# A change to a kernel

A Trainium2 kernel in raw Bass. Each change is traced through the code before it is run; then its result is given, and at the end why.

## The inputs

The reference program's inputs, by name, type and shape:

~~~text
L0_attn_a_X: float32 [8, 256, 128]
L0_attn_a_Wq: float32 [128, 256]
L0_attn_a_Wk: float32 [128, 256]
L0_attn_a_Wv: float32 [128, 256]
L0_attn_a_Wo: float32 [256, 128]
L0_attn_a_lambda_q1: float32 [16, 8]
L0_attn_a_lambda_k1: float32 [16, 8]
L0_attn_a_lambda_q2: float32 [16, 8]
L0_attn_a_lambda_k2: float32 [16, 8]
L0_attn_a_rms_scale: float32 [16]
L0_attn_b_Wq: float32 [128, 128]
L0_attn_b_Wk: float32 [128, 128]
L0_attn_b_Wv: float32 [128, 128]
L0_attn_b_Wo: float32 [128, 128]
L0_ffn_fc1_A: float32 [32, 128, 64]
L0_ffn_fc1_B: float32 [32, 64, 512]
L0_ffn_fc2_A: float32 [32, 512, 64]
L0_ffn_fc2_B: float32 [32, 64, 128]
L0_ffn_fc1_logits: float32 [32]
L0_ffn_fc2_logits: float32 [32]
~~~

## The kernel

This version passes the check below. Parts that the changes do not touch are left out, as marked.

~~~python
from contextlib import ExitStack
import numpy as np
import concourse.bass as bass
from concourse import mybir
F32 = mybir.dt.float32
BF16 = mybir.dt.bfloat16
I32 = mybir.dt.int32
ALU = mybir.AluOpType
ACT = mybir.ActivationFunctionType
AX = mybir.AxisListType.X
P = 128
SEQS, SEQ, D = 8, 256, 128
TILES = SEQS * SEQ // P
FIRST = 1
TPS = SEQ // P
HEADS, DH = 16, 8
DV = 2 * DH
MAPS = 2 * HEADS
F = 512
FCH = F // P
PRIMS, R = 32, 64
KR = PRIMS * R // P
LN_EPS = 1e-5
RMS_EPS = 1e-5
LIN_EPS = 1e-12
LAMBDA_INIT = 0.8
SCALE = float(1.0 / np.sqrt(DH))
NEG = -1e30
Q_PART = (0, 0, 1, 1, 0, 2)
K_PART = (0, 1, 0, 1, 2, 0)
TERMS = len(Q_PART)
SHIFT_ROWS = 2
SROWS = 96
XROWS = P
GMAPS = 16
GROUPS = SEQS * MAPS // GMAPS
UMAPS = 4
UNITS = SEQS * MAPS // UMAPS
UPG = GMAPS // UMAPS
UPS = MAPS // UMAPS
SLOTS = 16
BANKS_U = 3
L_SHIFT, L_EXP, L_PV, L_OT, L_VAUG = 4, 6, 7, 8, 5
L_DEN, L_DIFF, L_SQ, L_MS, L_NORM, L_OPT, L_OPROJ, L_STAT = 15, 16, 17, 18, 21, 22, 23, 23
ROOT_SEED = 0x5F3759DF
ROOT_STEPS, ROOT_FIRST = 11, 2
POINTS = 4
def live(index, count):
    return not isinstance(index, int) or 0 <= index < count
def past(value):
    return not isinstance(value, int) or value > 0
# ... lines 52 to 55 left out
def hybrid_kernel(nc, X, Wq, Wk, Wv, Wo, lq1, lk1, lq2, lk2, rms_scale, bWq, bWk, bWv, bWo,
# ... lines 57 to 59 left out
    parts_dram = nc.dram_tensor("qk_parts", (SEQS, 12, P, SEQ), BF16, kind="Internal").ap()
    with ExitStack() as ctx:
        def sb(name, shape, dt=F32):
            return ctx.enter_context(nc.sbuf_tensor(name, shape, dt))
        def sem(name):
            return ctx.enter_context(nc.semaphore(name))
        ps = ctx.enter_context(nc.psum_tensor("ps", [P, 8, 512], F32))
# ... lines 67 to 70 left out
        rstd = sb("rstd", [P, TILES])
        std = sb("std", [P, TILES])
# ... lines 73 to 76 left out
        upto = sb("upto", [P, P])
        ones = sb("ones", [P, P])
# ... lines 79 to 83 left out
        wbT = sb("wbT", [P, 4, D])
# ... lines 85 to 107 left out
        def carve(at, shape, dt=F32, parts=P):
            n = int(np.prod(shape))
            words = n if dt == F32 else n // 2
            ap = arena[0:parts, at:at + words]
            if dt != F32:
                ap = ap.bitcast(dt)
            names = "abcdef"[:len(shape)]
            if len(shape) > 1:
                ap = ap.rearrange(f"p ({' '.join(names)}) -> p {' '.join(names)}",
                                  **{k: s for k, s in zip(names[1:], shape[1:])})
            return ap, at + words
# ... lines 119 to 139 left out
        oT, at = carve(at, (TPS, 2, P))
        def q_stack(slot):
            return stack01[:, slot, 0] if slot < 2 else stack23[:, slot - 2, 0]
        def k_stack(slot):
            return stack01[:, slot, 1] if slot < 2 else stack23[:, slot - 2, 1]
# ... lines 145 to 153 left out
        tick_pool, tick_dve = sem("tick_pool"), sem("tick_dve")
# ... lines 155 to 187 left out
        def load_stack(eng, g, slot):
            half = slot % 2
            seq = (g - half) // 2 if isinstance(g, int) else g
            for t in range(TERMS):
                for side, part in ((0, Q_PART[t]), (1, K_PART[t])):
                    src = parts_dram[seq, 4 * part + 2 * side + half].rearrange("(m d) t -> d m t", d=DH)
                    dst = q_stack(slot) if side == 0 else k_stack(slot)
                    eng.dma_start(dst[DH * t:DH * (t + 1)], src).then_inc(stack_in[slot], 16)
        def carry_wait(eng, tick):
            eng.sem_inc(tick, 1)
# ... lines 198 to 212 left out
        FGROUPS = 4 + KR
        with nc.Block() as block:
            @block.sync
            def _(sp):
                sp.dma_start(xs[:, 0:4, :], x_tiles[:, 0:4, :]).then_inc(x_in[0], 16)
                for i, w in enumerate((Wq, Wk, Wv)):
                    sp.dma_start(wqkv[:, i, :], w).then_inc(w_in, 16)
                for i in range(1, 4):
                    sp.dma_start(xs[:, 4 * i:4 * i + 4, :], x_tiles[:, 4 * i:4 * i + 4, :]).then_inc(x_in[i], 16)
                for i, w in enumerate((bWq, bWk, bWv, bWo)):
                    sp.dma_start(wb_raw[:, i, :], w).then_inc(small_in, 16)
                sp.dma_start(wo_raw[:, :, :], Wo.rearrange("(c p) n -> p c n", p=P)).then_inc(small_in, 16)
                for i, w in enumerate((lq1, lk1, lq2, lk2)):
                    sp.dma_start(lam_in[:, i, :],
                                 w.rearrange("h d -> (h d)").partition_broadcast(P)).then_inc(small_in, 16)
                for i, w in enumerate((fc1_logits, fc2_logits)):
                    sp.dma_start(logits[:, i, :], w.partition_broadcast(P)).then_inc(small_in, 16)
                for i in range(P // DV):
                    sp.dma_start(rms_col[DV * i:DV * (i + 1), :],
                                 rms_scale.rearrange("(p a) -> p a", a=1)).then_inc(rms_in, 16)
                sp.dma_start(a1, fc1_A.rearrange("k d r -> d k r")).then_inc(factors_in[0], 16)
                for it in range(SEQS // 2):
                    c = KR // 4 * it
                    sp.dma_start(b1[:, c:c + KR // 4], fc1_B.rearrange("k r f -> (k r) f")
                                 .rearrange("(c p) f -> p c f", p=P)[:, c:c + KR // 4]).then_inc(factors_in[1], 16)
                    sp.dma_start(a2[:, it, :], fc2_A[:, it * P:(it + 1) * P, :].rearrange("k f r -> f k r"))\
                      .then_inc(factors_in[2], 16)
                    for u in range(2):
                        sp.wait_ge(low_done, 2 * (2 * it + u) + 2)
                        sp.dma_start(parts_dram[2 * it + u].rearrange("c p t -> p c t"),
                                     qk_parts[:, u]).then_inc(parts_out[u], 16)
                sp.dma_start(b2, fc2_B.rearrange("k r f -> (k r) f").rearrange("(c p) f -> p c f", p=P))\
                  .then_inc(factors_in[3], 16)
                for u in range(2):
                    sp.wait_ge(parts_out[u], 16 * SEQS // 2)
                sp.wait_ge(consts, 11)
                for g in range(2):
                    load_stack(sp, g, g)
            @block.gpsimd
            def _(pool):
                nc.gpsimd.memset(eps[:], LN_EPS).then_inc(eps_done, 1)
                nc.gpsimd.memset(ident[:], 0.0)
                nc.gpsimd.memset(upto[:], 1.0)
                nc.gpsimd.memset(ones[:], 1.0)
                nc.gpsimd.memset(future_bf[:], 0.0).then_inc(consts, 1)
                pool.wait_ge(consts, 1)
                nc.gpsimd.affine_select(out=ident[:], in_=ident[:], compare_op=ALU.not_equal, fill=1.0,
                                        base=0, pattern=[[-1, P]], channel_multiplier=1).then_inc(consts, 1)
                nc.gpsimd.affine_select(out=upto[:], in_=upto[:], compare_op=ALU.is_ge, fill=0.0,
                                        base=0, pattern=[[1, P]], channel_multiplier=-1).then_inc(consts, 1)
                nc.gpsimd.affine_select(out=future_bf[:], in_=future_bf[:], compare_op=ALU.is_ge, fill=NEG,
                                        base=0, pattern=[[0, UMAPS], [-1, P]],
                                        channel_multiplier=1).then_inc(consts, 1)
                pool.wait_ge(consts, 2)
                nc.gpsimd.tensor_copy(ident_bf[:], ident[:]).then_inc(consts, 1)
                nc.gpsimd.memset(values[:, :, :, DV], 1.0)
                for slot in range(2):
                    fill_stacks(pool, slot, consts, 5 + 3 * slot)
                def turn(it):
                    for u in range(2):
                        for side in range(2):
                            pool.wait_ge(mid_done, 2 * (2 * it + u) + side + 1)
                            nc.gpsimd.tensor_tensor(
                                qk_parts[:, u, 8 + 2 * side:10 + 2 * side, :].rearrange("p c t -> p (c t)"),
                                qk_rest[:, u, side, :],
                                qk_parts[:, u, 4 + 2 * side:6 + 2 * side, :].rearrange("p c t -> p (c t)"),
                                op=ALU.subtract).then_inc(low_done, 1)
                repeat(pool, SEQS // 2, turn)
# ... lines 281 to 522 left out
        S_BANK, T_BANK, O_BANK, OT_BANK, M_BANK = 0, 2, 4, 6, 7
# ... lines 524 to 541 left out
        with nc.Block() as block:
            @block.sync
            def _(sp):
                sp.wait_ge(filled_23, 6)
                load_stack(sp, 2, 2)
                load_stack(sp, 3, 3)
                def store_shift(g, slot):
                    sp.wait_ge(shift_lo, g + 1)
                    for part in range(SHIFT_ROWS):
                        sp.dma_start(q_stack(slot)[SROWS + part:SROWS + part + 1], shift[:, slot % 2, part, :])\
                          .then_inc(shift_in[slot], 16)
                store_shift(0, 0)
                with sp.Fori(0, GROUPS // 4 - 1) as it:
                    for k in range(4):
                        g = 4 * it + k
                        store_shift(g + 1, (k + 1) % 4)
                        sp.wait_ge(scoredT, BANKS_U * UPG * (g + 1))
                        load_stack(sp, 2 * (it + 1) + k // 2, k)
                for g in range(GROUPS - 4, GROUPS - 1):
                    store_shift(g + 1, (g + 1) % 4)
            @block.gpsimd
            def _(pool):
# ... lines 564 to 567 left out
                def emit(it, j):
                    n = unit(it, j, L_EXP)
                    if live(n, UNITS):
                        r = (j - L_EXP) % 2
                        for s in range(BANKS_U):
                            pool.wait_ge(exp_done, BANKS_U * n + s + 1)
                            carry_wait(pool, tick_pool)
                            if s < 2:
                                diag = probs[:, r, s, :].rearrange("p (m q) -> p m q", m=2)[:, :, 0:P]
# ... lines 577 to 582 left out
                    if (j - L_DEN) % UPS == 0 and live(b, SEQS):
# ... lines 584 to 587 left out
                        if past(b):
                            pool.wait_ge(post, FIRST + 4 * b)
                            pool.wait_ge(normed, FIRST + b)
                        nc.gpsimd.tensor_tensor(rden2, rden.rearrange("p t (h c) -> p t h c", c=2)[:, :, :, 1],
                                                lam[:].unsqueeze(1).to_broadcast([P, TPS, HEADS]),
                                                op=ALU.mult).then_inc(post, 1)
                        nc.gpsimd.tensor_tensor(o1.rearrange("p t h d -> p (t h) d"), num[:, :, 0, 0:DV],
                                                inv[:, :, 0:1].to_broadcast([P, TPS * HEADS, DV]),
                                                op=ALU.mult).then_inc(post, 1)
                    b = seq(it, j, L_DIFF)
                    if (j - L_DIFF) % UPS == 0 and live(b, SEQS):
                        v = (j - L_DIFF) // UPS % 2
                        num = o_sb[:, v].rearrange("p t (h c) d -> p (t h) c d", c=2)
                        pool.wait_ge(post, FIRST + 4 * b + 1)
                        nc.gpsimd.tensor_tensor(
                            o2.rearrange("p t h d -> p (t h) d"), num[:, :, 1, 0:DV],
                            rden2.rearrange("p t h -> p (t h)").unsqueeze(2).to_broadcast([P, TPS * HEADS, DV]),
                            op=ALU.mult).then_inc(post, 1)
                        pool.wait_ge(post, FIRST + 4 * b + 3)
                        nc.gpsimd.tensor_tensor(o1, o1, o2, op=ALU.subtract).then_inc(post, 1)
                    b = seq(it, j, L_SQ)
                    if (j - L_SQ) % UPS == 0 and live(b, SEQS):
                        pool.wait_ge(post, FIRST + 4 * b + 4)
                        if past(b):
                            pool.wait_ge(ms_raw, FIRST + b)
                        nc.gpsimd.tensor_tensor(osq, o1, o1, op=ALU.mult).then_inc(sq_done, 1)
                    b = seq(it, j, L_NORM)
                    if (j - L_NORM) % UPS == 0 and live(b, SEQS):
                        pool.wait_ge(root, FIRST + ROOT_STEPS * (b + 1))
                        if past(b):
                            pool.wait_ge(nT_done, FIRST + b)
                        nc.gpsimd.tensor_tensor(
                            o_n.rearrange("p t h d -> p (t h) d"), o1.rearrange("p t h d -> p (t h) d"),
                            mrms.unsqueeze(2).to_broadcast([P, TPS * HEADS, DV]),
                            op=ALU.mult).then_inc(normed, 1)
                turns(pool, emit)
            @block.scalar
            def _(act):
                def emit(it, j):
                    n = unit(it, j, L_EXP)
                    if live(n, UNITS):
                        r = (j - L_EXP) % 2
                        if past(n - 1):
                            act.wait_ge(pv_done, n - 1)
                        for s in range(BANKS_U):
                            act.wait_ge(scoredT, BANKS_U * n + s + 1)
                            bank = T_BANK + (j - L_EXP + s) % 2
                            nc.scalar.activation(probs[:, r, s, :], ps[:, bank, :], ACT.Exp,
                                                 scale=SCALE).then_inc(exp_done, 1)
                            g = group(it, j, L_SHIFT)
                            if s == 0 and (j - L_SHIFT) % UPG == 0 and live(g, GROUPS):
                                shift_high(it, j)
                    g = group(it, j, L_SHIFT)
                    if not live(n, UNITS) and (j - L_SHIFT) % UPG == 0 and live(g, GROUPS):
                        shift_high(it, j)
                    n = unit(it, j, L_PV)
                    if live(n, UNITS):
                        r = (j - L_PV) % 2
                        act.wait_ge(pv_done, n + 1)
                        if past(n - 1):
                            act.wait_ge(ott_done, n - 1)
                        nc.scalar.copy(ot_sb[:, r, :], ps[:, O_BANK + r, 0:SEQ]).then_inc(ot_copied, 1)
                    b = seq(it, j, L_VAUG)
                    if (j - L_VAUG) % UPS == 0 and live(b, SEQS):
                        if past(b - 1):
                            act.wait_ge(pv_done, UPS * (b - 1))
                        nc.scalar.copy(vaug[:, (j - L_VAUG) // UPS % 2].rearrange("p t h d -> p t (h d)"),
                                       values[:, bass.ds(TPS * b, TPS), :, :].rearrange("p t h d -> p t (h d)"))\
                            .then_inc(vaug_done, 1)
                    b = seq(it, j, L_OPT)
                    if (j - L_OPT) % UPS == 0 and live(b, SEQS):
                        act.wait_ge(nT_done, FIRST + b + 1)
                        nc.scalar.copy(oT.rearrange("p a b c -> p (a b c)"), ps[:, M_BANK, :])\
                            .then_inc(oT_done, 1)
                def shift_high(it, j):
                    g, k = group(it, j, L_SHIFT), (j - L_SHIFT) // UPG
                    act.wait_ge(maxT_done, g + 1)
                    if past(g - 1):
                        act.wait_ge(shift_in[(k - 2) % 4], 32 * (it + (k - 2) // 4 + 1))
                    nc.scalar.activation(shift[:, k % 2, 0, :], ps[0:GMAPS, M_BANK, 0:SEQ], ACT.Copy,
                                         scale=-1.0).then_inc(shift_hi, 1)
                turns(act, emit)
# ... lines 670 to 881 left out
        def feed_forward(tag, store):
            BT = 4
            BLOCKS = TILES // BT
# ... lines 885 to 893 left out
            with nc.Block() as block:
                @block.vector
                def _(dve):
                    dve.wait_ge(f_std, 1)
                    nc.vector.reciprocal(rstd[:], std[:]).then_inc(f_rstd, 1)
                    dve.wait_ge(f_rstd, 1)
                    def turn(it):
                        if past(it):
                            dve.wait_ge(f_xT, 2 * it)
                        for u in range(2):
                            for t in range(BT):
                                tile = BT * (2 * it + u) + t
                                last = nc.vector.tensor_scalar(xn[:, u, t, :], xs[:, tile, :],
                                                               moments[:, tile, 0:1], rstd[:, bass.ds(tile, 1)],
                                                               op0=ALU.subtract, op1=ALU.mult)
                            last.then_inc(f_xn, 1)
                        for u in range(2):
                            k = 2 * it + u
                            x4 = xs[:, bass.ds(BT * k, BT), :].rearrange("p t d -> p (t d)")
                            dve.wait_ge(f_down, k + 1)
                            nc.vector.tensor_tensor(x4, ps[:, 6 + u, :], x4, op=ALU.add).then_inc(f_res, 1)
                            if not store:
                                dve.wait_ge(f_res, k + 1)
                                token_moments(dve, tick_dve, BT * k, BT, f_st, f_mom, k)
                    repeat(dve, BLOCKS // 2, turn)
                @block.scalar
                def _(act):
                    nc.scalar.activation(std[:], moments[:, :, 1], ACT.Sqrt, bias=eps[:, 0:1]).then_inc(f_std, 1)
                    def turn(it):
                        for u in range(2):
                            act.wait_ge(f_xT, 2 * it + u + 1)
                            nc.scalar.copy(xnT[:, u, :], ps[:, u, :]).then_inc(f_xnT, 1)
                        for u in range(2):
                            k = 2 * it + u
                            if past(it):
                                act.wait_ge(f_down, 2 * it)
                            for c in range(FCH):
                                act.wait_ge(f_up, FCH * k + c + 1)
                                nc.scalar.activation(hT[:, u, c, :], ps[:, 2 + c, :],
                                                     ACT.Gelu_apprx_tanh).then_inc(f_gelu, 1)
                    repeat(act, BLOCKS // 2, turn)
                @block.tensor
                def _(pe):
                    def turn(it):
                        for u in range(2):
                            pe.wait_ge(f_xn, 2 * it + u + 1)
                            if past(it):
                                pe.wait_ge(f_xnT, 2 * it)
                            for t in range(BT):
                                last = nc.tensor.transpose(ps[:, u, t * P:(t + 1) * P], xn[:, u, t, :], ident[:])
                            last.then_inc(f_xT, 1)
                        for u in range(2):
                            k = 2 * it + u
                            pe.wait_ge(f_xnT, k + 1)
                            for c in range(FCH):
                                if u or past(it):
                                    pe.wait_ge(f_gelu, FCH * (k - 1) + c + 1)
                                nc.tensor.matmul(ps[:, 2 + c, :], w1[:, c * P:(c + 1) * P], xnT[:, u, :],
                                                 start=True, stop=True).then_inc(f_up, 1)
                        for u in range(2):
                            k = 2 * it + u
                            pe.wait_ge(f_gelu, FCH * (k + 1))
                            if past(it):
                                pe.wait_ge(f_res, 2 * it)
                            for t in range(BT):
                                for c in range(FCH):
                                    last = nc.tensor.matmul(ps[:, 6 + u, t * D:(t + 1) * D],
                                                            hT[:, u, c, t * P:(t + 1) * P], w2[:, c, :],
                                                            start=(c == 0), stop=(c == FCH - 1))
                            last.then_inc(f_down, 1)
                    repeat(pe, BLOCKS // 2, turn)
                if store:
                    @block.sync
                    def _(sp):
                        with sp.Fori(0, BLOCKS) as k:
                            sp.wait_ge(f_res, k + 1)
                            sp.dma_start(out_tiles[:, bass.ds(BT * k, BT), :], xs[:, bass.ds(BT * k, BT), :])\
                              .then_inc(stored, 16)
                        sp.wait_ge(stored, 16 * BLOCKS)
        def linear_attend():
            E1 = DH + 1
            EG = 3
# ... lines 976 to 984 left out
            inv, at = carve(at, (2, TPS, HEADS))
            o, at = carve(at, (2, TPS, D))
            oT_l, at = carve(at, (2, TPS * P))
            names = ("std rstd xn xT xnT qkv low exp phi v kv pre prod nd inv oraw o oT oTs out res st mom").split()
            L = {k: sem(f"l_{k}") for k in names}
            MID, BACK = 2, 3
            def slots(eng, emit):
                for m in range(4):
                    emit(m // 2, m % 2)
                with eng.Fori(2, SEQS // 2) as it:
                    for u in range(2):
                        emit(it, u)
                for m in range(BACK):
                    emit(SEQS // 2 + m // 2, m % 2)
            with nc.Block() as block:
                @block.gpsimd
                def _(pool):
                    def emit(it, u):
                        b = 2 * it + u
                        if live(b, SEQS):
                            for t in range(TPS):
                                pool.wait_ge(L["phi"], TPS * b + t + 1)
                                pool.wait_ge(L["v"], TPS * b + t + 1)
                                if past(b - 1):
                                    pool.wait_ge(L["pre"], 2 * EG * (b - 1))
                                kh = phi[:, u, t, D:2 * D].rearrange("p (h d) -> p h d", d=DH)
                                vh = vb[:, u, t, :].rearrange("p (h e) -> p e h", e=DH)
                                nc.gpsimd.tensor_tensor(
                                    kv[:, u, t, 0:DH, :].rearrange("p e (h d) -> p e h d", d=DH),
                                    kh.unsqueeze(1).to_broadcast([P, DH, HEADS, DH]),
                                    vh.unsqueeze(3).to_broadcast([P, DH, HEADS, DH]), op=ALU.mult)\
                                    .then_inc(L["kv"], 1)
                                nc.gpsimd.tensor_copy(kv[:, u, t, DH, :], phi[:, u, t, D:2 * D])\
                                    .then_inc(L["kv"], 1)
                        b = 2 * it + u - MID
                        if live(b, SEQS):
                            pool.wait_ge(L["inv"], b + 1)
                            if past(b - 1):
                                pool.wait_ge(L["oT"], b - 1)
                            for t in range(TPS):
                                last = nc.gpsimd.tensor_tensor(
                                    o[:, u, t, :].rearrange("p (h e) -> p e h", e=DH), nd[:, u, t, 0:DH, :],
                                    inv[:, u, t, :].unsqueeze(1).to_broadcast([P, DH, HEADS]), op=ALU.mult)
                            last.then_inc(L["oraw"], 1)
                            pool.wait_ge(L["oraw"], b + 1)
                            carry_wait(pool, tick_pool)
                            nc.gpsimd.tensor_scalar(o[:, u], o[:, u], LIN_EPS, None, op0=ALU.add)\
                                .then_inc(L["o"], 1)
                    slots(pool, emit)
                @block.scalar
                def _(act):
                    nc.scalar.activation(std[:], moments[:, :, 1], ACT.Sqrt, bias=eps[:, 0:1]).then_inc(L["std"], 1)
                    def emit(it, u):
                        b = 2 * it + u
                        if live(b, SEQS):
                            act.wait_ge(L["xT"], b + 1)
                            if past(b - 1):
                                act.wait_ge(L["qkv"], TPS * (b - 1))
                            nc.scalar.copy(xnT[:, u, :], ps[:, 0, 0:TPS * P]).then_inc(L["xnT"], 1)
                            for t in range(TPS):
                                act.wait_ge(L["qkv"], TPS * b + t + 1)
                                if past(b - 1):
                                    act.wait_ge(L["kv"], 2 * TPS * (b - 1))
                                act.wait_ge(L["low"], TPS * b + t + 1)
                                nc.scalar.copy(vb[:, u, t, :], ps[:, 1 + t, 2 * D:3 * D]).then_inc(L["v"], 1)
                                nc.scalar.activation(low[:, u, t, :], low[:, u, t, :], ACT.Exp)\
                                    .then_inc(L["exp"], 1)
                        b = 2 * it + u - BACK
                        if live(b, SEQS):
                            act.wait_ge(L["oT"], b + 1)
                            if past(b - 1):
                                act.wait_ge(L["out"], FIRST + b - 1)
                            nc.scalar.copy(oT_l[:, (u - BACK) % 2, :], ps[:, 7, 0:TPS * P]).then_inc(L["oTs"], 1)
                    slots(act, emit)
                @block.vector
                def _(dve):
                    dve.wait_ge(L["std"], 1)
                    nc.vector.reciprocal(rstd[:], std[:]).then_inc(L["rstd"], 1)
                    dve.wait_ge(L["rstd"], 1)
                    def emit(it, u):
                        b = 2 * it + u
                        if live(b, SEQS):
                            if past(b - 1):
                                dve.wait_ge(L["xT"], b - 1)
                            for t in range(TPS):
                                tile = TPS * b + t
                                last = nc.vector.tensor_scalar(xn[:, u, t, :], xs[:, tile, :],
                                                               moments[:, tile, 0:1], rstd[:, bass.ds(tile, 1)],
                                                               op0=ALU.subtract, op1=ALU.mult)
                            last.then_inc(L["xn"], 1)
                        b = 2 * it + u - MID
                        if live(b, SEQS):
                            for t in range(TPS):
                                qb = phi[:, u, t, 0:D].unsqueeze(1).to_broadcast([P, EG, D])
                                for e in range(EG):
                                    i = EG * t + e
                                    dve.wait_ge(L["pre"], 2 * EG * b + i + 1)
                                    if past(TPS * b + t - 1):
                                        dve.wait_ge(L["nd"], TPS * b + t - 1)
                                    nc.vector.tensor_tensor(
                                        prod[:, t, EG * e:EG * e + EG, :],
                                        ps[:, 3 + (2 * EG * u + i) % 4, 0:EG * D].rearrange("p (e d) -> p e d", e=EG),
                                        qb, op=ALU.mult).then_inc(L["prod"], 1)
                            for t in range(TPS):
                                dve.wait_ge(L["prod"], 2 * EG * b + EG * (t + 1))
                                if past(b - 1):
                                    dve.wait_ge(L["oraw"], b - 1)
                                nc.vector.tensor_reduce(
                                    out=nd[:, u, t].rearrange("p e h -> p (e h)"),
                                    in_=prod[:, t].rearrange("p e (h d) -> p (e h) d", d=DH), axis=AX,
                                    op=ALU.add).then_inc(L["nd"], 1)
                            dve.wait_ge(L["nd"], TPS * (b + 1))
                            nc.vector.reciprocal(inv[:, u], nd[:, u, :, DH, :]).then_inc(L["inv"], 1)
                        b = 2 * it + u
                        if live(b, SEQS):
                            for t in range(TPS):
                                dve.wait_ge(L["qkv"], TPS * b + t + 1)
                                nc.vector.tensor_scalar(low[:, u, t, :], ps[:, 1 + t, 0:2 * D], 0.0, None,
                                                        op0=ALU.min).then_inc(L["low"], 1)
                            for t in range(TPS):
                                dve.wait_ge(L["exp"], TPS * b + t + 1)
                                if past(b - 1):
                                    dve.wait_ge(L["kv"], 2 * TPS * (b - 1))
                                nc.vector.scalar_tensor_tensor(
                                    out=phi[:, u, t, :], in0=ps[:, 1 + t, 0:2 * D], scalar=0.0,
                                    in1=low[:, u, t, :], op0=ALU.max, op1=ALU.add).then_inc(L["phi"], 1)
                        b = 2 * it + u - BACK
                        if live(b, SEQS):
                            dve.wait_ge(L["out"], FIRST + b + 1)
                            x2 = xs[:, bass.ds(2 * b, 2), :].rearrange("p t d -> p (t d)")
                            nc.vector.tensor_tensor(x2, ps[:, 7, 256:256 + TPS * D], x2, op=ALU.add)\
                                .then_inc(L["res"], 1)
                            dve.wait_ge(L["res"], b + 1)
                            token_moments(dve, tick_dve, TPS * b, TPS, L["st"], L["mom"], b)
                    slots(dve, emit)
                @block.tensor
                def _(pe):
                    pe.sem_inc(L["out"], FIRST)
                    def emit(it, u):
                        b = 2 * it + u
                        if live(b, SEQS):
                            pe.wait_ge(L["xn"], b + 1)
                            if past(b):
                                pe.wait_ge(L["xnT"], b)
                            for t in range(TPS):
                                last = nc.tensor.transpose(ps[:, 0, t * P:(t + 1) * P], xn[:, u, t, :], ident[:])
                            last.then_inc(L["xT"], 1)
                        c = 2 * it + u - MID
                        for i in range(2 * EG):
                            if i == 2 and live(b, SEQS):
                                for t in range(TPS):
                                    pe.wait_ge(L["xnT"], b + 1)
                                    if past(b):
                                        pe.wait_ge(L["phi"], TPS * b)
                                    nc.tensor.matmul(ps[:, 1 + t, 0:3 * D], xnT[:, u, t * P:(t + 1) * P],
                                                     wbT[:, 0:3, :].rearrange("p a b -> p (a b)"),
                                                     start=True, stop=True).then_inc(L["qkv"], 1)
                            if live(c, SEQS):
                                t, e = i // EG, i % EG
                                pe.wait_ge(L["kv"], 2 * TPS * c + 2 * (t + 1))
                                if past(2 * EG * c + i - 3):
                                    pe.wait_ge(L["prod"], 2 * EG * c + i - 3)
                                bank = ps[:, 3 + (2 * EG * u + i) % 4, 0:EG * D]
                                rows = kv[:, u, t, EG * e:EG * e + EG, :].rearrange("p e d -> p (e d)")
                                last = nc.tensor.matmul(bank, upto[:], rows, start=True, stop=(t == 0))
                                if t == 1:
                                    rows = kv[:, u, 0, EG * e:EG * e + EG, :].rearrange("p e d -> p (e d)")
                                    last = nc.tensor.matmul(bank, ones[:], rows, start=False, stop=True)
                                last.then_inc(L["pre"], 1)
                        b = 2 * it + u - BACK
                        if live(b, SEQS):
                            w = (u - BACK) % 2
                            pe.wait_ge(L["o"], b + 1)
                            if past(b):
                                pe.wait_ge(L["res"], b)
                            for t in range(TPS):
                                last = nc.tensor.transpose(ps[:, 7, t * P:(t + 1) * P], o[:, w, t, :], ident[:])
                            last.then_inc(L["oT"], 1)
                            pe.wait_ge(L["oTs"], b + 1)
                            for t in range(TPS):
                                last = nc.tensor.matmul(ps[:, 7, 256 + t * D:256 + (t + 1) * D],
                                                        oT_l[:, w, t * P:(t + 1) * P], wbT[:, 3, :],
                                                        start=True, stop=True)
                            last.then_inc(L["out"], 1)
                    slots(pe, emit)
# ... lines 1170 to 1172 left out
_INS = ['L0_attn_a_X', 'L0_attn_a_Wq', 'L0_attn_a_Wk', 'L0_attn_a_Wv', 'L0_attn_a_Wo',
# ... lines 1174 to 1177 left out
_OUTS = [((SEQS, SEQ, D), 'float32')]
def kernel(**inputs):
# ... lines 1180 to 1185 left out
    for name in _INS:
        a = _np.ascontiguousarray(inputs[name])
        arrays[f"in_{name}_dram"] = a
        args.append(nc.dram_tensor(f"in_{name}_dram", a.shape, _mybir.dt.from_np(a.dtype), kind="ExternalInput").ap())
    for i, (shape, dtype) in enumerate(_OUTS):
        dt = _mybir.dt.from_np(_np.dtype(dtype))
        args.append(nc.dram_tensor(f"out_{i}_dram", shape, dt, kind="ExternalOutput").ap())
# ... lines 1193 to 1196 left out
~~~

## The check

Each version is built for the chip and then run in the instruction-level simulator with its race detector on. The run must end, and the outputs must be finite and agree with the reference within bounds. A version can fail by a data race, a semaphore race, a deadlock, NaN or inf, wrong values, a read of memory that it has not written, or a refusal by the build. The simulator fills memory that was never written with NaN and refuses most reads of bytes that still belong to an earlier tile.

## Change 1, to the kernel above

~~~diff
--- before.py
+++ after.py
@@ -544,13 +544,13 @@
             def _(sp):
                 sp.wait_ge(filled_23, 6)
                 load_stack(sp, 2, 2)
-                load_stack(sp, 3, 3)
                 def store_shift(g, slot):
                     sp.wait_ge(shift_lo, g + 1)
                     for part in range(SHIFT_ROWS):
                         sp.dma_start(q_stack(slot)[SROWS + part:SROWS + part + 1], shift[:, slot % 2, part, :])\
                           .then_inc(shift_in[slot], 16)
                 store_shift(0, 0)
+                load_stack(sp, 3, 3)
                 with sp.Fori(0, GROUPS // 4 - 1) as it:
                     for k in range(4):
                         g = 4 * it + k
@@ -985,9 +985,9 @@
             inv, at = carve(at, (2, TPS, HEADS))
             o, at = carve(at, (2, TPS, D))
             oT_l, at = carve(at, (2, TPS * P))
-            names = ("std rstd xn xT xnT qkv low exp phi v kv pre prod nd inv oraw o oT oTs out res st mom").split()
+            names = ("std rstd xn xT xnT qkv neg exp phi v kv pre prod nd inv oraw o oT oTs out res st mom").split()
             L = {k: sem(f"l_{k}") for k in names}
-            MID, BACK = 2, 3
+            PROJ, SUM, BACK = 1, 2, 3
             def slots(eng, emit):
                 for m in range(4):
                     emit(m // 2, m % 2)
@@ -999,68 +999,107 @@
             with nc.Block() as block:
                 @block.gpsimd
                 def _(pool):
+                    pool.sem_inc(L["oraw"], FIRST)
                     def emit(it, u):
-                        b = 2 * it + u
+                        b, w = 2 * it + u - BACK, (u - BACK) % 2
+                        if live(b, SEQS):
+                            pool.wait_ge(L["inv"], b + 1)
+                            if past(b - 1):
+                                pool.wait_ge(L["oT"], FIRST + b - 1)
+                            for t in range(TPS):
+                                last = nc.gpsimd.tensor_tensor(
+                                    o[:, w, t, :].rearrange("p (h e) -> p e h", e=DH), nd[:, w, t, 0:DH, :],
+                                    inv[:, w, t, :].unsqueeze(1).to_broadcast([P, DH, HEADS]), op=ALU.mult)
+                            last.then_inc(L["oraw"], 1)
+                            pool.wait_ge(L["oraw"], FIRST + b + 1)
+                            carry_wait(pool, tick_pool)
+                            nc.gpsimd.tensor_scalar(o[:, w], o[:, w], LIN_EPS, None, op0=ALU.add)\
+                                .then_inc(L["o"], 1)
+                        b, w = 2 * it + u - PROJ, (u - PROJ) % 2
                         if live(b, SEQS):
                             for t in range(TPS):
                                 pool.wait_ge(L["phi"], TPS * b + t + 1)
                                 pool.wait_ge(L["v"], TPS * b + t + 1)
                                 if past(b - 1):
                                     pool.wait_ge(L["pre"], 2 * EG * (b - 1))
-                                kh = phi[:, u, t, D:2 * D].rearrange("p (h d) -> p h d", d=DH)
-                                vh = vb[:, u, t, :].rearrange("p (h e) -> p e h", e=DH)
+                                kh = phi[:, w, t, D:2 * D].rearrange("p (h d) -> p h d", d=DH)
+                                vh = vb[:, w, t, :].rearrange("p (h e) -> p e h", e=DH)
                                 nc.gpsimd.tensor_tensor(
-                                    kv[:, u, t, 0:DH, :].rearrange("p e (h d) -> p e h d", d=DH),
+                                    kv[:, w, t, 0:DH, :].rearrange("p e (h d) -> p e h d", d=DH),
                                     kh.unsqueeze(1).to_broadcast([P, DH, HEADS, DH]),
                                     vh.unsqueeze(3).to_broadcast([P, DH, HEADS, DH]), op=ALU.mult)\
                                     .then_inc(L["kv"], 1)
-                                nc.gpsimd.tensor_copy(kv[:, u, t, DH, :], phi[:, u, t, D:2 * D])\
+                                nc.gpsimd.tensor_copy(kv[:, w, t, DH, :], phi[:, w, t, D:2 * D])\
                                     .then_inc(L["kv"], 1)
-                        b = 2 * it + u - MID
-                        if live(b, SEQS):
-                            pool.wait_ge(L["inv"], b + 1)
-                            if past(b - 1):
-                                pool.wait_ge(L["oT"], b - 1)
-                            for t in range(TPS):
-                                last = nc.gpsimd.tensor_tensor(
-                                    o[:, u, t, :].rearrange("p (h e) -> p e h", e=DH), nd[:, u, t, 0:DH, :],
-                                    inv[:, u, t, :].unsqueeze(1).to_broadcast([P, DH, HEADS]), op=ALU.mult)
-                            last.then_inc(L["oraw"], 1)
-                            pool.wait_ge(L["oraw"], b + 1)
-                            carry_wait(pool, tick_pool)
-                            nc.gpsimd.tensor_scalar(o[:, u], o[:, u], LIN_EPS, None, op0=ALU.add)\
-                                .then_inc(L["o"], 1)
                     slots(pool, emit)
                 @block.scalar
                 def _(act):
                     nc.scalar.activation(std[:], moments[:, :, 1], ACT.Sqrt, bias=eps[:, 0:1]).then_inc(L["std"], 1)
                     def emit(it, u):
+                        b, w = 2 * it + u - PROJ, (u - PROJ) % 2
+                        if live(b, SEQS):
+                            for t in range(TPS):
+                                act.wait_ge(L["qkv"], TPS * b + t + 1)
+                                if past(b - 1):
+                                    act.wait_ge(L["phi"], TPS * (b - 1))
+                                nc.scalar.activation(low[:, w, t, :], ps[:, 1 + t, 0:2 * D], ACT.Relu,
+                                                     scale=-1.0).then_inc(L["neg"], 1)
+                                if past(b - 1):
+                                    act.wait_ge(L["kv"], 2 * TPS * (b - 1))
+                                nc.scalar.copy(vb[:, w, t, :], ps[:, 1 + t, 2 * D:3 * D]).then_inc(L["v"], 1)
+                                act.wait_ge(L["neg"], TPS * b + t + 1)
+                                nc.scalar.activation(low[:, w, t, :], low[:, w, t, :], ACT.Exp, scale=-1.0)\
+                                    .then_inc(L["exp"], 1)
                         b = 2 * it + u
                         if live(b, SEQS):
                             act.wait_ge(L["xT"], b + 1)
                             if past(b - 1):
                                 act.wait_ge(L["qkv"], TPS * (b - 1))
                             nc.scalar.copy(xnT[:, u, :], ps[:, 0, 0:TPS * P]).then_inc(L["xnT"], 1)
-                            for t in range(TPS):
-                                act.wait_ge(L["qkv"], TPS * b + t + 1)
-                                if past(b - 1):
-                                    act.wait_ge(L["kv"], 2 * TPS * (b - 1))
-                                act.wait_ge(L["low"], TPS * b + t + 1)
-                                nc.scalar.copy(vb[:, u, t, :], ps[:, 1 + t, 2 * D:3 * D]).then_inc(L["v"], 1)
-                                nc.scalar.activation(low[:, u, t, :], low[:, u, t, :], ACT.Exp)\
-                                    .then_inc(L["exp"], 1)
-                        b = 2 * it + u - BACK
-                        if live(b, SEQS):
-                            act.wait_ge(L["oT"], b + 1)
+                        b, w = 2 * it + u - BACK, (u - BACK) % 2
+                        if live(b, SEQS):
+                            act.wait_ge(L["oT"], FIRST + b + 1)
                             if past(b - 1):
                                 act.wait_ge(L["out"], FIRST + b - 1)
-                            nc.scalar.copy(oT_l[:, (u - BACK) % 2, :], ps[:, 7, 0:TPS * P]).then_inc(L["oTs"], 1)
+                            nc.scalar.copy(oT_l[:, w, :], ps[:, 7, 0:TPS * P]).then_inc(L["oTs"], 1)
                     slots(act, emit)
                 @block.vector
                 def _(dve):
                     dve.wait_ge(L["std"], 1)
                     nc.vector.reciprocal(rstd[:], std[:]).then_inc(L["rstd"], 1)
                     dve.wait_ge(L["rstd"], 1)
+                    def weigh(it, u, i):
+                        b, w = 2 * it + u - SUM, (u - SUM) % 2
+                        if live(b, SEQS):
+                            t, e = i // EG, i % EG
+                            dve.wait_ge(L["pre"], 2 * EG * b + i + 1)
+                            if past(TPS * b + t - 1):
+                                dve.wait_ge(L["nd"], TPS * b + t - 1)
+                            nc.vector.tensor_tensor(
+                                prod[:, t, EG * e:EG * e + EG, :],
+                                ps[:, 3 + (2 * EG * w + i) % 4, 0:EG * D].rearrange("p (e d) -> p e d", e=EG),
+                                phi[:, w, t, 0:D].unsqueeze(1).to_broadcast([P, EG, D]),
+                                op=ALU.mult).then_inc(L["prod"], 1)
+                    def sum_width(it, u, t):
+                        b, w = 2 * it + u - SUM, (u - SUM) % 2
+                        if live(b, SEQS):
+                            dve.wait_ge(L["prod"], 2 * EG * b + EG * (t + 1))
+                            if past(b - 1):
+                                dve.wait_ge(L["oraw"], FIRST + b - 1)
+                            nc.vector.tensor_reduce(
+                                out=nd[:, w, t].rearrange("p e h -> p (e h)"),
+                                in_=prod[:, t].rearrange("p e (h d) -> p (e h) d", d=DH), axis=AX,
+                                op=ALU.add).then_inc(L["nd"], 1)
+                    def elu(it, u, t):
+                        b, w = 2 * it + u - PROJ, (u - PROJ) % 2
+                        if live(b, SEQS):
+                            dve.wait_ge(L["exp"], TPS * b + t + 1)
+                            if past(b - 1):
+                                dve.wait_ge(L["kv"], 2 * TPS * (b - 1))
+                                dve.wait_ge(L["prod"], 2 * EG * (b - 1))
+                            nc.vector.scalar_tensor_tensor(
+                                out=phi[:, w, t, :], in0=ps[:, 1 + t, 0:2 * D], scalar=0.0,
+                                in1=low[:, w, t, :], op0=ALU.max, op1=ALU.add).then_inc(L["phi"], 1)
                     def emit(it, u):
                         b = 2 * it + u
                         if live(b, SEQS):
@@ -1072,42 +1111,19 @@
                                                                moments[:, tile, 0:1], rstd[:, bass.ds(tile, 1)],
                                                                op0=ALU.subtract, op1=ALU.mult)
                             last.then_inc(L["xn"], 1)
-                        b = 2 * it + u - MID
-                        if live(b, SEQS):
-                            for t in range(TPS):
-                                qb = phi[:, u, t, 0:D].unsqueeze(1).to_broadcast([P, EG, D])
-                                for e in range(EG):
-                                    i = EG * t + e
-                                    dve.wait_ge(L["pre"], 2 * EG * b + i + 1)
-                                    if past(TPS * b + t - 1):
-                                        dve.wait_ge(L["nd"], TPS * b + t - 1)
-                                    nc.vector.tensor_tensor(
-                                        prod[:, t, EG * e:EG * e + EG, :],
-                                        ps[:, 3 + (2 * EG * u + i) % 4, 0:EG * D].rearrange("p (e d) -> p e d", e=EG),
-                                        qb, op=ALU.mult).then_inc(L["prod"], 1)
-                            for t in range(TPS):
-                                dve.wait_ge(L["prod"], 2 * EG * b + EG * (t + 1))
-                                if past(b - 1):
-                                    dve.wait_ge(L["oraw"], b - 1)
-                                nc.vector.tensor_reduce(
-                                    out=nd[:, u, t].rearrange("p e h -> p (e h)"),
-                                    in_=prod[:, t].rearrange("p e (h d) -> p (e h) d", d=DH), axis=AX,
-                                    op=ALU.add).then_inc(L["nd"], 1)
+                        weigh(it, u, 0)
+                        elu(it, u, 0)
+                        elu(it, u, 1)
+                        weigh(it, u, 1)
+                        weigh(it, u, 2)
+                        sum_width(it, u, 0)
+                        for i in range(EG, 2 * EG):
+                            weigh(it, u, i)
+                        sum_width(it, u, 1)
+                        b, w = 2 * it + u - SUM, (u - SUM) % 2
+                        if live(b, SEQS):
                             dve.wait_ge(L["nd"], TPS * (b + 1))
-                            nc.vector.reciprocal(inv[:, u], nd[:, u, :, DH, :]).then_inc(L["inv"], 1)
-                        b = 2 * it + u
-                        if live(b, SEQS):
-                            for t in range(TPS):
-                                dve.wait_ge(L["qkv"], TPS * b + t + 1)
-                                nc.vector.tensor_scalar(low[:, u, t, :], ps[:, 1 + t, 0:2 * D], 0.0, None,
-                                                        op0=ALU.min).then_inc(L["low"], 1)
-                            for t in range(TPS):
-                                dve.wait_ge(L["exp"], TPS * b + t + 1)
-                                if past(b - 1):
-                                    dve.wait_ge(L["kv"], 2 * TPS * (b - 1))
-                                nc.vector.scalar_tensor_tensor(
-                                    out=phi[:, u, t, :], in0=ps[:, 1 + t, 0:2 * D], scalar=0.0,
-                                    in1=low[:, u, t, :], op0=ALU.max, op1=ALU.add).then_inc(L["phi"], 1)
+                            nc.vector.reciprocal(inv[:, w], nd[:, w, :, DH, :]).then_inc(L["inv"], 1)
                         b = 2 * it + u - BACK
                         if live(b, SEQS):
                             dve.wait_ge(L["out"], FIRST + b + 1)
@@ -1120,7 +1136,34 @@
                 @block.tensor
                 def _(pe):
                     pe.sem_inc(L["out"], FIRST)
+                    pe.sem_inc(L["oT"], FIRST)
+                    def running_sums(it, u, i):
+                        b, w = 2 * it + u - SUM, (u - SUM) % 2
+                        if live(b, SEQS):
+                            t, e = i // EG, i % EG
+                            pe.wait_ge(L["kv"], 2 * TPS * b + 2 * (t + 1))
+                            if past(2 * EG * b + i - 3):
+                                pe.wait_ge(L["prod"], 2 * EG * b + i - 3)
+                            bank = ps[:, 3 + (2 * EG * w + i) % 4, 0:EG * D]
+                            rows = kv[:, w, t, EG * e:EG * e + EG, :].rearrange("p e d -> p (e d)")
+                            last = nc.tensor.matmul(bank, upto[:], rows, start=True, stop=(t == 0))
+                            if t == 1:
+                                rows = kv[:, w, 0, EG * e:EG * e + EG, :].rearrange("p e d -> p (e d)")
+                                last = nc.tensor.matmul(bank, ones[:], rows, start=False, stop=True)
+                            last.then_inc(L["pre"], 1)
                     def emit(it, u):
+                        b, w = 2 * it + u - PROJ, (u - PROJ) % 2
+                        if live(b, SEQS):
+                            for t in range(TPS):
+                                pe.wait_ge(L["xnT"], b + 1)
+                                if past(b):
+                                    pe.wait_ge(L["phi"], TPS * b)
+                                    pe.wait_ge(L["v"], TPS * b)
+                                nc.tensor.matmul(ps[:, 1 + t, 0:3 * D], xnT[:, w, t * P:(t + 1) * P],
+                                                 wbT[:, 0:3, :].rearrange("p a b -> p (a b)"),
+                                                 start=True, stop=True).then_inc(L["qkv"], 1)
+                        for i in range(EG):
+                            running_sums(it, u, i)
                         b = 2 * it + u
                         if live(b, SEQS):
                             pe.wait_ge(L["xn"], b + 1)
@@ -1129,37 +1172,18 @@
                             for t in range(TPS):
                                 last = nc.tensor.transpose(ps[:, 0, t * P:(t + 1) * P], xn[:, u, t, :], ident[:])
                             last.then_inc(L["xT"], 1)
-                        c = 2 * it + u - MID
-                        for i in range(2 * EG):
-                            if i == 2 and live(b, SEQS):
-                                for t in range(TPS):
-                                    pe.wait_ge(L["xnT"], b + 1)
-                                    if past(b):
-                                        pe.wait_ge(L["phi"], TPS * b)
-                                    nc.tensor.matmul(ps[:, 1 + t, 0:3 * D], xnT[:, u, t * P:(t + 1) * P],
-                                                     wbT[:, 0:3, :].rearrange("p a b -> p (a b)"),
-                                                     start=True, stop=True).then_inc(L["qkv"], 1)
-                            if live(c, SEQS):
-                                t, e = i // EG, i % EG
-                                pe.wait_ge(L["kv"], 2 * TPS * c + 2 * (t + 1))
-                                if past(2 * EG * c + i - 3):
-                                    pe.wait_ge(L["prod"], 2 * EG * c + i - 3)
-                                bank = ps[:, 3 + (2 * EG * u + i) % 4, 0:EG * D]
-                                rows = kv[:, u, t, EG * e:EG * e + EG, :].rearrange("p e d -> p (e d)")
-                                last = nc.tensor.matmul(bank, upto[:], rows, start=True, stop=(t == 0))
-                                if t == 1:
-                                    rows = kv[:, u, 0, EG * e:EG * e + EG, :].rearrange("p e d -> p (e d)")
-                                    last = nc.tensor.matmul(bank, ones[:], rows, start=False, stop=True)
-                                last.then_inc(L["pre"], 1)
-                        b = 2 * it + u - BACK
-                        if live(b, SEQS):
-                            w = (u - BACK) % 2
+                        running_sums(it, u, EG)
+                        b, w = 2 * it + u - BACK, (u - BACK) % 2
+                        if live(b, SEQS):
                             pe.wait_ge(L["o"], b + 1)
                             if past(b):
                                 pe.wait_ge(L["res"], b)
                             for t in range(TPS):
                                 last = nc.tensor.transpose(ps[:, 7, t * P:(t + 1) * P], o[:, w, t, :], ident[:])
                             last.then_inc(L["oT"], 1)
+                        running_sums(it, u, EG + 1)
+                        running_sums(it, u, EG + 2)
+                        if live(b, SEQS):
                             pe.wait_ge(L["oTs"], b + 1)
                             for t in range(TPS):
                                 last = nc.tensor.matmul(ps[:, 7, 256 + t * D:256 + (t + 1) * D],
~~~

### Trace

1. Inventory in diff order.
- SP, attention block: `load_stack(sp, 3, 3)` moves behind `store_shift(0, 0)`. Touches stack slot 3, `stack_in[3]`, `shift_lo`, `shift_in[0]`.
- Names: semaphore `low` becomes `neg`; `MID, BACK` becomes `PROJ, SUM, BACK = 1, 2, 3`.
- Pool: `oraw` offset by FIRST; `o` work moves from lag 2 to lag 3 and goes first; `kv` moves to lag 1, buffers indexed by `w`.
- ACT: lag 1 does Relu, `vb` copy and Exp from banks 1 and 2; then `xnT` and `oT_l`.
- DVE: `weigh`, `sum_width` and `elu` interleaved; the min instruction is gone; a `prod` wait is added.
- PE: projection at lag 1, running sums split up, `oT` offset by FIRST, `v` wait added.

2. SP move. Can `shift_lo >= 1` need slot 3? `store_shift(0, 0)` needs group 0's shift, at lag L_SHIFT = 4 units, while a group spans UPG = 4 units. Group 3 would start at unit 12 in that numbering. The scoring order on PE is left out; the printed lags put group 3 well after shift 0. `filled_23 >= 6` is still waited before both loads. Slot 3 rows 0..47 and slot 0 rows 96 and 97 are disjoint, and the two semaphores are separate. The loop reloads slot 3 only after `scoredT`. No fault appears in the printed lines.

3. Slot arithmetic. `slots` emits m = 0..3, then it = 2, 3 (m = 4..7), then m = 8, 9, 10. Lag 1 is live for m = 1..8, lag 2 for 2..9, lag 3 for 3..10: each covers b = 0..7. At it=2, u=0 the register b values are 4, 3, 2, 1, all legitimate. Is `w` right? For lag 3, b=1 gives (0-3)%2 = 1; for lag 1, b=3 gives (0-1)%2 = 1; for lag 2, b=2 gives 0. Parity matches everywhere.

4. FIRST offsets. At b=1 inside the loop the pool waits `oT >= FIRST + 0 = 1`, met by `pe.sem_inc(L["oT"], FIRST)`. ACT waits `FIRST + b + 1`, so b=0 needs 2: the offset plus one transpose group. `oraw`: pool self-wait FIRST+b+1, DVE FIRST+b-1 at b=2 needs 2, meaning o of sequence 0 is done. Every printed waiter of the two semaphores carries the offset, and each semaphore is raised by one engine only. Counts agree.

5. ACT values and hazards. `low = relu(-x)`, then `exp(-low) = exp(min(x,0))`; with `max(x,0) +` in `elu` that is the old phi. Same-engine read after write: Exp waits `neg >= TPS*b+t+1`; closed. Overwriting `low[:, w]` for b=2 waits `phi >= 2`, sequence 0 complete. `vb` for b=2 waits `kv >= 4`, sequence 0 complete. Relu and Copy read PSUM as ACT may. The Trainium skill's ScalarE page says cheap functions such as relu are in every table set.

6. Banks 1 and 2. Can `elu` on DVE read bank 1+t while ACT still reads it? `elu` waits `exp`; on ACT, Relu and the `vb` copy precede Exp of the same t. The PSUM page calls the ScalarE queue strict FIFO, so both bank reads come ahead of Exp. ACT's t=1 reads are in bank 2 while `elu` t=0 is in bank 1. PE rewriting the banks for b waits `phi >= 2b` and `v >= 2b`, covering DVE and ACT reads. `elu` needs no direct `qkv` wait: ACT took it before the Relu that leads to `exp`.

7. phi. Writing phi[w] for b=2 waits `kv >= 4` and `prod >= 6`: pool reads and weigh reads of sequence 0 are over. Does `weigh` see phi finished on its own engine? For b=0, i=0: `pre >= 1` follows PE's `kv >= 2`, which follows pool's `phi >= 1`. For i=3, `pre >= 4` follows `kv >= 4`, hence `phi >= 2`. The ordering chain survives the removed in-line code.

8. Running sums. Bank 3+(6w+i)%4: b=0 gives 3,4,5,6,3,4; b=1 gives 5,6,3,4,5,6; b=2 starts at 3. That is the global index mod 4. Reuse waits `prod >= 6b+i-3`: b=0, i=4 needs 1, exactly the reader of bank 3; b=7, i=5 needs 44, indices up to 43, while its own index is 47. `prod[:, t]` reuse at b=1, t=0 waits `nd >= 1`; at b=1, t=1, `nd >= 2`. All correct.

9. kv, nd, inv, o. kv[w] for b=2 waits `pre >= 6`, and the t=1 matmuls that also read kv t=0 are within those six. nd[w] for b=2 waits `oraw >= FIRST+1`; inv follows on the same engine behind that wait, and its own `nd >= TPS*(b+1)` covers both reductions. Pool reads nd[w] after `inv >= b+1`. o[w] for b=2 waits `oT >= 2`, the offset plus sequence 0. The in-place add waits its own `oraw`. Nothing is left open here.

10. Bank 7 and bank 0. Transposes for b wait `res >= b`; output matmuls wait `oTs >= b+1`; the running sums now between them touch banks 3..6 only. `oT_l[w]` for b=2 waits `out >= FIRST+1`. Bank 0 is rewritten after `xnT >= b`; xnT[u] is rewritten at b=2 after `qkv >= 2`; xn[u] after `xT >= b-1`.

11. Could the new order deadlock? Trip m=4 is followed.
- PE: qkv(3) needs xnT 4 and phi 6, v 6, all from trip 3.
- PE: rs0..2 of sequence 2 need kv(2) from pool trip 3 and prod up to 11 (trip 3).
- DVE: xn(4), weigh 0 of sequence 2 after rs0; `elu`(3) needs ACT Exp(3), which needs only qkv(3) from this trip.
- PE: transpose(4) needs xn(4), first on DVE. rs3 needs prod 12 (trip 3).
- Pool: o(1) needs inv(1), made in DVE trip 3, so PE's transpose of o(1) runs.
- PE: rs4 needs prod 13 (weigh 0), rs5 needs prod 14 (weigh 1, behind `elu`, independent of later PE work).
- ACT: xnT(4) after transpose(4), then oTs(1); PE out(1); DVE res(1).
- Pool kv(3) needs pre 12, trip 3.
No edge leads backward. Start-up m=0 has xn, transpose and xnT only; m=1 has qkv(0) through kv(0). Tail m=8: qkv(7), rs(6); m=9: rs(7), o(6); m=10: o(7), out(7), res(7). Each drains.

12. Leftovers. No printed use of `L["low"]` or `MID` remains; `low` the buffer stays. Reassigned `b` in PE's `emit` is not disturbed by `running_sums`, whose names are local. `moments` of a sequence are rewritten at lag 3, after its xn; the all-tile `std` read is waited first. No buffer grows.

13. Weighing. No wait was found short and no cycle was found. The riskiest access is PE's rewrite of banks 1 and 2 with DVE and ACT both reading them, closed by `pe.wait_ge(L["phi"], TPS * b)` and `pe.wait_ge(L["v"], TPS * b)`; next is the phi overwrite, closed by the `kv` wait and the `prod` wait. The residue is the unseen PE scoring order behind the SP move. The forecast is a pass.

Verdict before the run: it passes the check (chance of passing: 90 in 100).

### Result

The version passed the check.

## Why change 1 passed

A near version failed with a data race:

~~~text
PsumBankConflict: PSUM bank conflict (core 0): DVE READ(ps) and the earlier Activation READ(ps) both use PSUM bank 1, partitions 0-31, and nothing orders them: the earlier instruction is Activation instruction #371 and engine DVE is only synchronized with Activation instructions through #370.
Prior Instruction I-5036 : ACT TensorCopy out=[dt.float32@arena_set+3072:[[20480, 128], [1, 128]]] in=[dt.float32@ps_set+768:[[4096, 128], [1, 128]]]  update:S[l_v]++1
[cut]
~~~

From that version to this one:

~~~diff
--- before.py
+++ after.py
@@ -1045,10 +1045,10 @@
                                 nc.scalar.activation(low[:, w, t, :], ps[:, 1 + t, 0:2 * D], ACT.Relu,
                                                      scale=-1.0).then_inc(L["neg"], 1)
+                                if past(b - 1):
+                                    act.wait_ge(L["kv"], 2 * TPS * (b - 1))
+                                nc.scalar.copy(vb[:, w, t, :], ps[:, 1 + t, 2 * D:3 * D]).then_inc(L["v"], 1)
                                 act.wait_ge(L["neg"], TPS * b + t + 1)
                                 nc.scalar.activation(low[:, w, t, :], low[:, w, t, :], ACT.Exp, scale=-1.0)\
                                     .then_inc(L["exp"], 1)
-                                if past(b - 1):
-                                    act.wait_ge(L["kv"], 2 * TPS * (b - 1))
-                                nc.scalar.copy(vb[:, w, t, :], ps[:, 1 + t, 2 * D:3 * D]).then_inc(L["v"], 1)
                         b = 2 * it + u
                         if live(b, SEQS):
~~~

The tightest place is PSUM banks 1 and 2, read by both ACT and DVE, as they were before the change. For each `t`, ACT reads bank 1+t in the Relu and in `nc.scalar.copy(vb[:, w, t, :], ps[:, 1 + t, 2 * D:3 * D])`; DVE reads it in `elu`, whose link to ACT is `dve.wait_ge(L["exp"], TPS * b + t + 1)`. In this version the copy is issued before the Exp that raises `exp`, so the wait covers both ACT reads.

In the near version the copy stood after the Exp. The same wait then reached only as far as the Exp. The message shows this: DVE reads bank 1, the earlier access is the ACT copy that updates `l_v`, instruction #371, and DVE is synchronized only through #370, which is likely the Exp. The message prints no DVE instruction; `elu` is the likely one. Columns differ (0 to 255 against 256 to 383), but the rule goes by bank and quadrant, read against read included. That rule is in the message and in the Trainium skill's PSUM page.

PE's next write of the banks is held by `pe.wait_ge(L["phi"], TPS * b)` and `pe.wait_ge(L["v"], TPS * b)`. ACT's next reads follow `qkv`, hence that write.

The trace in hindsight. The forecast was right. Step 6 decided it: it asked whether `elu` can read bank 1+t while ACT still does, and closed it by the copy standing before the Exp. That is exactly the order whose reversal failed. Step 13 ranked PE's rewrite of the banks as the riskiest access; the near version's run points to the ACT and DVE reads of step 6 instead. The recounted waits of steps 7 to 9 hold: `prod >= 6` at b=2, `prod >= 44` at b=7, i=5, and `oraw >= 2` at b=2. Step 2 rested partly on the left-out scoring order on PE; the pass settles that doubt for the simulator. The table-set remark in step 5 is the skill's, and the pass settles nothing about the chip.

To carry over. When a change reorders the reads of a PSUM bank that two engines share, check that the increment the other engine waits on comes from the first engine's last read of that bank, reads of other columns included, or from a compute instruction or a drain that the first engine issues after it, or from an instruction that a third engine issues behind its own wait on such an increment.
